# A change to a kernel

A Trainium2 kernel in raw Bass. Each change is traced through the code before it is run; then its result is given, and at the end why.

## The inputs

From the reference program:

~~~python
kernel_name = 'mk_decoder_postln_d1_seqx_r4_c6f8db'
~~~

The reference program's inputs, by name, type and shape:

~~~text
x: float32 [1, 2048, 256]
ctx_1024: float32 [1, 1601, 256]
L0_attn_Wq: float32 [256, 1024]
L0_attn_Wkv: float32 [256, 2048]
L0_attn_Wout: float32 [1024, 256]
L0_attn_b_out: float32 [256]
L0_attn_pos_emb: float32 [64, 64]
L0_xattn_Wq: float32 [256, 256]
L0_xattn_bq: float32 [256]
L0_xattn_Wk: float32 [256, 256]
L0_xattn_bk: float32 [256]
L0_xattn_Wv: float32 [256, 256]
L0_xattn_bv: float32 [256]
L0_xattn_Wo: float32 [256, 256]
L0_xattn_bo: float32 [256]
L0_ffn_U1: float32 [256, 64]
L0_ffn_V1: float32 [64, 1024]
L0_ffn_b1: float32 [1024]
L0_ffn_U2: float32 [1024, 64]
L0_ffn_V2: float32 [64, 256]
L0_ffn_b2: float32 [256]
~~~

## The kernel

This version passes the check below. Parts that the changes do not touch are left out, as marked.

~~~python
import concourse.bass as bass
from concourse import mybir
from contextlib import ExitStack
F32 = mybir.dt.float32
F32R = mybir.dt.float32r
I16 = mybir.dt.int16
I32 = mybir.dt.int32
ALU = mybir.AluOpType
ACT = mybir.ActivationFunctionType
AX = mybir.AxisListType
N, D = 2048, 256
H, C, T = 16, 64, 64
P = 128
NT = N // P
DC = D // P
BANK = 512
PAIRS = NT // 2
G = H * PAIRS
STEP = N // PAIRS
W = 176
# ... lines 21 to 31 stand in the diff
WINDOW0, WINDOW1 = 3, 6
FIRST = 4
LASTP = G - PAIRS
LASTV = G - NT
M = 1601
MT = (M + P - 1) // P
# ... lines 38 to 40 left out
def wait_apart(eng, sem, value, waited):
    eng.wait_ge(sem, value)
    eng.sem_inc(waited, 1)
def slots_before(g, late):
    if late:
        return SLOTS0 + SLOTS * LASTP + LATE_SLOTS * (g - LASTP)
    return SLOTS0 + SLOTS * g
class Slots:
    def __init__(self):
        self.last = [0, 1, 2, 3]
# ... lines 51 to 55 left out
def early_parts(A):
    flat = A["xT"][:, :, :].rearrange("p c n -> p (c n)")
# ... lines 58 to 62 left out
def load_early(eng, A, loaded):
    c, parts = A["ctx_1024"][0], early_parts(A)
    eng.dma_start(parts["cx"][:, 0:MT - 1, :],
                  c[0:(MT - 1) * P, :].rearrange("(t p) d -> p t d", p=P)).then_inc(loaded, 16)
    eng.dma_start(parts["cx"][0:MR, MT - 1, :], c[(MT - 1) * P:M, :]).then_inc(loaded, 16)
    eng.dma_start(parts["Wk2"], A["L0_xattn_Wk"].rearrange("(c p) n -> p c n", p=P)).then_inc(loaded, 16)
    for k in range(DC):
        eng.dma_start(parts["bk"][:, k:k + 1],
# ... lines 71 to 77 stand in the diff
        def pb(name, shape, dt=F32):
            return ctx.enter_context(nc.psum_tensor(name, shape, dt))
        def sem(name):
            return ctx.enter_context(nc.semaphore(name))
        xT = A["xT"]
        xv = sb("xv", [P, DC, P])
# ... lines 84 to 91 left out
        sums = sb("sums", [P, 2, 2])
        rowsum = sb("rowsum", [P, 2])
        q_far = sb("q_far", [P, P])
        k_near = sb("k_near", [C, 2, W + T])
        q_now = sb("q_now", [P, 2 * P])
        probs = sb("probs", [P, 2, N])
        probsT = sb("probsT", [P, 2, NT, P])
        table = sb("table", [P, T])
        tanh = sb("tanh", [P, 2, W])
        passed = sb("passed", [P, 2, W])
        near_table_in = sb("near_table_in", [P, 2, W])
        behind = sb("behind", [P, 2, W])
        cut = sb("cut", [P, 2, W])
        rnd = sb("rnd", [P, 2, W])
        frac = cut
        dist = sb("dist", [P, 2, W], I16)
        even = sb("even", [P, 2, W], I16)
        mask = sb("mask", [P, BITS, 2, W], I16)
        z = sb("z", [P, 2, 2, W])
# ... lines 111 to 117 stand in the diff
        mx = sb("mx", [P, 2, 4])
        nbias = sb("nbias", [P, 2])
        rsum = sb("rsum", [P, 2])
        Sc = pb("Sc", [P, 4 * BANK])
        rings = pb("rings", [P, 2, BANK])
# ... lines 123 to 126 left out
        near_win = rings[:, :, 0:W]
        near_E = rings[:, :, W:W + T]
        x_in = [sem(f"x_in{j}") for j in range(NT // 4)]
        pos_in = sem("pos_in")
        w_in = sem("w_in")
        xv_in = sem("xv_in")
        far_in = sem("far_in")
# ... lines 134 to 140 stand in the diff
        near_full = sem("near_full")
        near_out = sem("near_out")
        bank_full = sem("bank_full")
        exp_done = sem("exp_done")
        out_full = sem("out_full")
# ... lines 146 to 150 left out
        summed = sem("summed")
        dve_unit = sem("dve_unit")
        bias_ready = sem("bias_ready")
        rsum_done = sem("rsum_done")
        scanned = sem("scanned")
        shifted = sem("shifted")
        step_in = sem("step_in")
        rounded = sem("rounded")
        dist_in = sem("dist_in")
        z_in = sem("z_in")
        prod_done = sem("prod_done")
        corr_done = sem("corr_done")
        block = ctx.enter_context(nc.Block())
        UNIT = 3
        def queries(h, odd, block, unit=None):
            half = slice(0, C) if odd else slice(C, P)
            if unit is None:
                return qk[half, h % 2, int(odd), bass.ds(block // 2 * STEP, STEP)]
# ... lines 169 to 177 stand in the diff
            for j in range(NT // 4):
                sp.dma_start(xs[:, 4 * j:4 * j + 4, :],
                             x[0, 4 * j * P:4 * (j + 1) * P, :].rearrange("(t p) d -> p t d", p=P))\
                    .then_inc(x_in[j], 16)
            for half in range(2):
                sp.dma_start(cut[half * C:(half + 1) * C, 0, 0:T], pos[:, :]).then_inc(pos_in, 16)
            def load_far(g, odd):
                h, t = g // PAIRS, g % PAIRS
                for i in range(2):
                    rows = slice(0, C) if i else slice(C, P)
                    sp.dma_start(q_far[rows, :], queries(h, odd, t, i)).then_inc(far_in, 16)
            def load_near(h):
                sp.dma_start(k_near[:, h % 2, 0:W], qk[C:P, h % 2, 1, HALF - W:HALF]).then_inc(k_near_in, 16)
# ... lines 191 to 194 left out
            def weights(h, values=True):
                for part in range(2):
                    sp.dma_start(wqk[:, :, part * 2 * C:part * 2 * C + C],
                                 Wq[:, bass.ds(h * C, C)].rearrange("(c p) n -> p c n", p=P)).then_inc(w_in, 16)
                sp.dma_start(wqk[:, :, C:2 * C],
                             Wkv[:, bass.ds(h * C, C)].rearrange("(c p) n -> p c n", p=P)).then_inc(w_in, 16)
                if values:
                    sp.dma_start(wv[:, :, :],
                                 Wkv[:, bass.ds((h + 1) // 2 * 2 * C + H * C, 2 * C)]
                                 .rearrange("(c p) n -> p c n", p=P)).then_inc(w_in, 16)
            def load_tile(g):
                sp.dma_start(xv[:, :, :], xT[:, :, bass.ds((g % NT) * P, P)]).then_inc(xv_in, 16)
# ... lines 207 to 222 left out
            def body(g, odd, late=False, first=False, tile=True, far=True, head=False, near=False):
                base = slots_before(g, late)
                if far:
                    wait_apart(sp, near_full, g + 2, waited)
                    wait_apart(sp, slot_out, 8 + 2 * PAIRS if first else base - 4, waited)
# ... lines 228 to 234 left out
                wait_apart(sp, bank_full, g * 4 + 4, waited)
# ... lines 236 to 247 left out
            with sp.Fori(1, LASTV // PAIRS - 1) as h:
                body(h * PAIRS, False, head=True)
                body(h * PAIRS + 1, True, near=True)
                with sp.Fori(2, PAIRS, 2) as t:
# ... lines 252 to 256 left out
            with sp.Fori(LASTV - PAIRS + 2, LASTV, 2) as g:
# ... lines 258 to 262 left out
            with sp.Fori(LASTV + 2, LASTP, 2) as g:
                body(g, False, tile=False)
                body(g + 1, True, tile=False)
            sp.wait_ge(slot_full, slots_before(LASTP - 1, False) + Slots().values + 1)
            load_early(sp, A, A["ctx_in"])
            body(LASTP, False, late=True, tile=False, head=True)
            body(LASTP + 1, True, late=True, tile=False)
            with sp.Fori(LASTP + 2, G - 2, 2) as g:
                body(g, False, late=True, tile=False)
                body(g + 1, True, late=True, tile=False)
            body(G - 2, False, late=True, tile=False, far=False)
        @block.gpsimd
        def _(pool):
            nc.gpsimd.memset(fold[:, :], 0.0).then_inc(consts, 1)
            nc.gpsimd.memset(near_table_in[:, :, :], 0.0).then_inc(consts, 1)
            for half in range(2):
                pool.wait_ge(consts, 2 + half)
                nc.gpsimd.affine_select(out=fold[:, :], in_=fold[:, :], compare_op=ALU.not_equal, fill=1.0,
                                        base=-half * C, pattern=[[-1, C]], channel_multiplier=1).then_inc(consts, 1)
            pool.wait_ge(consts, 4)
            for odd in range(2):
                of_q, of_k = (slice(0, C), slice(C, P)) if odd else (slice(C, P), slice(0, C))
                nc.gpsimd.memset(qk_scale[of_q, odd:odd + 1], C ** -0.5).then_inc(consts, 1)
                nc.gpsimd.memset(qk_scale[of_k, odd:odd + 1], 1.0).then_inc(consts, 1)
            def start_table(c):
                pool.wait_ge(near_out, c * 2 + 2)
                if not (isinstance(c, int) and c == 0):
                    wait_apart(pool, corr_done, c, waited)
                nc.gpsimd.tensor_copy(z[:, 0, :, :], near_table_in[:, :, :]).then_inc(z_in, 1)
            def products(c):
# ... lines 293 to 304 stand in the diff
                act.wait_ge(slot_full, s + 1)
                nc.scalar.activation(xT[:, s % 2, s // 2 * BANK:(s // 2 + 1) * BANK], ring[s % 2][:, :],
                                     ACT.Copy).then_inc(slot_out, 1)
            act.wait_ge(consts, 8)
            act.wait_ge(dve_consts, 5)
            def project(s, odd, base, k, alone=False):
                h, b = s // PAIRS, (s + 7) % PAIRS
                act.wait_ge(slot_full, base + k + 1)
                nc.scalar.activation(qk[:, h % 2, int(odd), bass.ds(b // 2 * STEP, STEP)], ring[k % 2][:, 0:STEP],
                                     ACT.Copy, scale=qk_scale[:, int(odd):int(odd) + 1])\
                    .then_inc(slot_out, 2 if alone else 1)
            def first_values(s, base):
                act.wait_ge(slot_full, base + 2)
                nc.scalar.activation(V[:, 0:2, bass.ds(s * 2, 2), 0:C].rearrange("p e t c -> p t e c"),
                                     ring[1][:, 0:4 * C].rearrange("p (t e c) -> p t e c", c=C, e=2),
                                     ACT.Copy).then_inc(slot_out, 1)
            def values(g, base, k):
                act.wait_ge(slot_full, base + k + 1)
                nc.scalar.activation(V[:, bass.ds((g // NT + 1) % 2 * 2, 2), g % NT, 0:C],
                                     ring[k % 2][:, 0:2 * C].rearrange("p (e c) -> p e c", c=C),
                                     ACT.Copy).then_inc(slot_out, 1)
            def near_tanh(c):
                act.wait_ge(near_full, c + 1)
                nc.scalar.activation(tanh[:, :, :],
                                     near_win, ACT.Tanh, scale=-0.5).then_inc(near_out, 1)
# ... lines 330 to 336 stand in the diff
                                     bias=bias_rnd[:, :]).then_inc(rounded, 1)
            def distances(c):
                act.wait_ge(rounded, c + 1)
                nc.scalar.activation(dist[:, :, :], rnd[:, :, :], ACT.Identity, scale=2.0,
                                     bias=bias_dist[:, :]).then_inc(dist_in, 1)
            def near_table(c, first=False):
                if not first:
                    wait_apart(act, z_in, c, waited)
                nc.scalar.activation(near_table_in[:, :, W - T:W], near_E, ACT.Copy).then_inc(near_out, 1)
            for s in range(PAIRS):
                project(s, s % 2 == 0, 8 + s * 2, 0)
                first_values(s, 8 + s * 2)
                if s == WINDOW0:
                    near_tanh(0)
                    near_table(0, first=True)
# ... lines 352 to 365 left out
            def scale(g, u):
                h, t = g // PAIRS, g % PAIRS
                if u == 0:
                    act.wait_ge(rsum_done, g + 1)
                    wait_apart(act, turned, g + 1, waited)
                nc.scalar.activation(attn[:, t * 2 + u, bass.ds(h * C, C)], turns[:, u * C:(u + 1) * C], ACT.Copy,
                                     scale=rsum[:, u:u + 1]).then_inc(scaled, 1)
# ... lines 373 to 376 left out
            def exp_half(g, u, half):
                if half == 0:
                    act.wait_ge(bias_ready, g * 2 + u + 1)
                cols = slice(half * 2 * BANK, (half + 1) * 2 * BANK)
                nc.scalar.activation(probs[:, u, cols], Sc[:, cols], ACT.Exp, bias=nbias[:, u:u + 1],
                                     accum_out=sums[:, u, half:half + 1]).then_inc(exp_done, 1)
# ... lines 383 to 429 left out
        def _(pe):
# ... lines 431 to 461 left out
            def window(c, par):
                pe.wait_ge(far_in, c * 32 + 32)
                for i in range(2):
                    rows = slice(0, C) if i else slice(C, P)
                    keys = k_near[:, par, :] if i else qk[C:P, par, 1, HALF - W:QK]
                    last = nc.tensor.matmul(rings[:, i, 0:W + T], q_far[rows, :], keys,
                                            start=True, stop=True)
                last.then_inc(near_full, 1)
# ... lines 470 to 484 left out
            def logits(par, u, half):
                cols = slice(half * BANK, (half + 1) * BANK)
# ... lines 487 to 491 left out
                last.then_inc(bank_full, 1)
# ... lines 493 to 499 left out
            def outputs(g, base, slots, empty=True):
# ... lines 501 to 503 left out
                for t in range(NT):
                    if t % 4 == 0:
                        pe.wait_ge(slot_out, base + slots[t // 4] + 1)
                    half = t % 2 * C
# ... lines 508 to 518 left out
            def body(g, odd, par, late=False, first=False, proj=True, val=True, far=True, far_par=None,
# ... lines 520 to 525 left out
                if not first:
                    wait_apart(pe, exp_done, g * 4 - 1, waited)
                logits(par, 0, 0)
                if not first:
                    wait_apart(pe, exp_done, g * 4, waited)
# ... lines 531 to 537 left out
                if far:
                    wait_apart(pe, slot_out, base + at.now[0], waited)
                    window(g + 2, par if far_par is None else far_par)
                wait_apart(pe, exp_done, g * 4 + 1, waited)
                logits(par, 1, 0)
                wait_apart(pe, exp_done, g * 4 + 2, waited)
# ... lines 544 to 548 left out
                if not first:
# ... lines 550 to 555 left out
            def head(at, par, start=0, **kw):
# ... lines 557 to 559 left out
                with pe.Fori(2, PAIRS - 2, 2) as t:
                    body(at + t, False, par, **kw)
                    body(at + t + 1, True, par, **kw)
                if "late" in kw:
# ... lines 564 to 566 left out
            body(0, False, 0, first=True)
# ... lines 568 to 572 left out
            head(LASTP, 1, late=True, proj=False, val=False)
            body(G - 2, False, 1, late=True, proj=False, val=False, far=False)
            body(G - 1, True, 1, late=True, proj=False, val=False, far=False)
            base, at = slots_before(G, True), Slots()
            pe.wait_ge(exp_done, 4 * G)
            for n in range(4):
                transposes(1, base, at.last, n)
            outputs(G - 1, base, at.last)
            turns_of(G - 1)
# ... lines 582 to 588 stand in the diff
            dve.wait_ge(dve_consts, 5)
            dve.wait_ge(pos_in, 32)
            nc.vector.tensor_scalar(table[:, :], posx[:, ::-1], cut[:, 0, T - 1:T], float(C) ** 0.5,
                                    ALU.subtract, ALU.mult).then_inc(tabled, 1)
            dve.wait_ge(tabled, 1)
            for par in range(2):
# ... lines 595 to 630 stand in the diff
            def slopes(c):
                after(c, "shift 1")
                nc.vector.tensor_tensor(z[:, 1, :, 1:W], z[:, 0, :, 1:W], z[:, 0, :, 0:W - 1],
                                        ALU.subtract).then_inc(shifted, 1)
            def last_shift(c):
# ... lines 636 to 718 stand in the diff
                body(g)
            with dve.Fori(LASTP, G - 2) as g:
# ... lines 721 to 731 stand in the diff
        def pb(name, shape, dt=F32):
            return ctx.enter_context(nc.psum_tensor("all_" + name, shape, dt))
        def sem(name):
            return ctx.enter_context(nc.semaphore("all_" + name))
        satrow = sb("satrow", [P, 1])
        satone = sb("satone", [1, 1])
        flag = sb("flag", [1, 1], I32)
        xT = sb("xT", [P, DC, N])
# ... lines 740 to 743 left out
        qT = sb("qT", [C, N])
        kT = sb("kT", [C, N])
        V = sb("V", [P, NT, VW])
        q_now = sb("q_now", [C, P])
        posx = sb("posx", [C, T])
        table = sb("table", [C, T])
        etab = sb("etab", [P, T])
        slope = sb("slope", [P, T])
        probs = sb("probs", [P, N])
        rem = sb("rem", [P, N])
        piece = sb("piece", [P, N])
        enc = sb("enc", [P, N])
        ones = sb("ones", [P, N])
        probsT = sb("probsT", [P, NT, P])
        nbias = sb("nbias", [P, 1])
        rsum = sb("rsum", [P, 1])
        Sc = pb("Sc", [P, 4 * BANK])
# ... lines 761 to 764 left out
        sat_done = sem("sat_done")
        sat_turned = sem("sat_turned")
        flag_ready = sem("flag_ready")
# ... lines 768 to 782 left out
        exp_done = sem("exp_done")
        out_full = sem("out_full")
        rsum_done = sem("rsum_done")
# ... lines 786 to 792 left out
        def needed(eng):
            eng.wait_ge(flag_ready, 1)
            return eng.value_load(flag[0:1, 0:1], min_val=0, max_val=1)
        @block.sync
        def _(sp):
            with sp.If(needed(sp) > 0):
# ... lines 799 to 806 left out
                with sp.Fori(0, H) as h:
# ... lines 808 to 811 left out
                    for s in range(PAIRS):
                        wait_apart(sp, slot_full, h * HEAD + (X_SLOTS + 2 * (N // BANK) + s), waited)
                        sp.dma_start(xv[:, :, :], xT[:, :, s * 2 * P:(s + 1) * 2 * P]).then_inc(xv_in, 16)
        @block.scalar
        def _(act):
            with act.If(needed(act) > 0):
# ... lines 818 to 821 left out
                for s in range(X_SLOTS):
                    half, c = s // 4, s % 4 // 2
                    at = half * N // 2 + s % 2 * BANK
                    empty(s, s % 2, xT[:, c, at:at + BANK], ring[s % 2][:, :])
                with act.Fori(0, H) as h:
                    base = h * HEAD + X_SLOTS
                    for b in range(N // BANK):
                        empty(base + b, b % 2, qT[:, b * BANK:(b + 1) * BANK], ring[b % 2][0:C, :],
                              scale=C ** -0.5)
# ... lines 831 to 835 left out
                    with act.Fori(0, NT) as t:
                        u = h * NT + t
                        act.wait_ge(slot_out, h * HEAD + t * 4 + (X_SLOTS + PROJ))
                        nc.scalar.activation(q_now[:, :], qT[:, bass.ds(t * P, P)], ACT.Copy).then_inc(q_ready, 1)
                        act.wait_ge(logits_full, u + 1)
                        nc.scalar.activation(probs[:, :], Sc[:, :], ACT.Tanh, scale=0.5).then_inc(tanh_done, 1)
                        nc.scalar.activation(etab[:, :], tab[:, 0:T], ACT.Copy).then_inc(etab_done, 1)
                        act.wait_ge(bias_ready, u + 1)
                        nc.scalar.activation(probs[:, :], enc[:, :], ACT.Exp, bias=nbias[:, 0:1])\
                            .then_inc(exp_done, 1)
# ... lines 846 to 849 left out
        def _(pe):
            pe.wait_ge(sat_done, 1)
            nc.tensor.transpose(out[0:1, 0:P], satrow[:, 0:1], ident[:, :]).then_inc(sat_turned, 1)
            with pe.If(needed(pe) > 0):
                for s in range(X_SLOTS):
                    half, c = s // 4, s % 4 // 2
                    pe.wait_ge(x_in, 16 * half + 16)
# ... lines 857 to 864 left out
                with pe.Fori(0, H) as h:
                    base = h * HEAD + X_SLOTS
                    wait_apart(pe, w_in, h * 48 + 48, waited)
                    for n in range(2 * (N // BANK)):
# ... lines 869 to 884 left out
                    with pe.Fori(0, NT) as t:
                        u = h * NT + t
                        wait_apart(pe, q_ready, u + 1, waited)
                        for b in range(4):
                            nc.tensor.matmul(Sc[:, b * BANK:(b + 1) * BANK], q_now[:, :],
                                             kT[:, b * BANK:(b + 1) * BANK], start=True, stop=True)
                        nc.tensor.matmul(tab[:, 0:T], q_now[:, :], table[:, :], start=True, stop=True)\
                            .then_inc(logits_full, 1)
                        wait_apart(pe, exp_done, u + 1, waited)
                        for s in range(4):
                            wait_apart(pe, slot_out, h * HEAD + t * 4 + (X_SLOTS + PROJ + s - 1), waited)
                            for j in range(4):
                                lo = (4 * s + j) * P
                                last = nc.tensor.transpose(ring[s % 2][:, j * P:(j + 1) * P], probs[:, lo:lo + P],
                                                           ident[:, :])
# ... lines 900 to 903 left out
                                                    start=k == 0, stop=k == NT - 1)
                        last.then_inc(out_full, 1)
        @block.gpsimd
        def _(pool):
            with pool.If(needed(pool) > 0):
# ... lines 909 to 919 stand in the diff
                nc.vector.tensor_scalar(table[:, :], posx[:, :][:, ::-1], posx[:, T - 1:T], float(C) ** 0.5,
                                        ALU.subtract, ALU.mult).then_inc(consts, 1)
                nc.vector.memset(slope[:, :], 0.0).then_inc(consts, 1)
                dve.wait_ge(consts, 4)
                def after(u, n):
                    wait_apart(dve, stepped, u * STEPS + n, waited)
                with dve.Fori(0, H) as h:
                    with dve.Fori(0, NT) as t:
                        u = h * NT + t
                        wait_apart(dve, tanh_done, u + 1, waited)
                        nc.vector.tensor_tensor_scan(rem[:, ::-1], probs[:, ::-1], ones[:, :], 0.0,
                                                     ALU.add, ALU.add).then_inc(stepped, 1)
                        after(u, 1)
                        nc.vector.tensor_scalar(rem[:, :], rem[:, :], 2.0 * (T - 1), None,
                                                ALU.min).then_inc(stepped, 1)
                        wait_apart(dve, etab_done, u + 1, waited)
                        nc.vector.tensor_tensor(slope[:, 1:T], etab[:, 0:T - 1], etab[:, 1:T],
                                                ALU.subtract).then_inc(stepped, 1)
                        after(u, 3)
                        nc.vector.tensor_scalar(slope[:, 1:T], slope[:, 1:T], 0.5, None, ALU.mult)\
                            .then_inc(stepped, 1)
                        nc.vector.tensor_scalar(enc[:, :], rem[:, :], 0.0, etab[:, T - 1:T],
                                                ALU.mult, ALU.add).then_inc(stepped, 1)
                        after(u, 5)
                        with dve.Fori(0, T - 1) as p:
# ... lines 945 to 948 left out
                            nc.vector.scalar_tensor_tensor(enc[:, :], piece[:, :], slope[:, bass.ds(T - 1 - p, 1)],
                                                           enc[:, :], ALU.mult, ALU.add)
                            nc.vector.tensor_scalar(rem[:, :], rem[:, :], -2.0, None, ALU.add).then_inc(pieced, 1)
                            wait_apart(dve, pieced, at + 2, piece_waited)
                        nc.vector.tensor_tensor(enc[:, :], Sc[:, :], enc[:, :], ALU.add).then_inc(stepped, 1)
                        after(u, 6)
                        nc.vector.tensor_reduce(nbias[:, :], enc[:, :], AX.X, ALU.max, negate=True)\
                            .then_inc(bias_ready, 1)
                        wait_apart(dve, out_full, u + 1, waited)
                        nc.vector.reciprocal(rsum[:, :], out[:, C:VW]).then_inc(rsum_done, 1)
                        wait_apart(dve, rsum_done, u + 1, waited)
                        nc.vector.tensor_scalar(attn[:, t, bass.ds(h * C, C)], out[:, 0:C], rsum[:, 0:1],
                                                None, ALU.mult).then_inc(out_read, 1)
def cross_and_ffn(nc, A, out):
    with ExitStack() as ctx:
        def sb(name, shape, dt=F32):
            return ctx.enter_context(nc.sbuf_tensor(name, shape, dt))
        def pb(name, shape, dt=F32):
            return ctx.enter_context(nc.psum_tensor(name, shape, dt))
        def sem(name):
            return ctx.enter_context(nc.semaphore(name))
        ident, attn, started, waited = A["ident"], A["attn"], A["ident_ready"], A["waited"]
# ... lines 971 to 1018 left out
        half = sb("half", [P, 1])
        mx = sb("mx2", [P, 4])
        nbias = sb("nbias2", [P, 1])
        rs = sb("rs2", [P, 1])
        Sc = pb("Sc2", [P, 4 * BANK])
# ... lines 1024 to 1039 left out
        exp_done = sem("exp_done2")
# ... lines 1041 to 1077 left out
        def _(sp):
            for dst, name in ((Wv2, "L0_xattn_Wv"), (Wout, "L0_attn_Wout"),
                              (Wq2, "L0_xattn_Wq"), (Wo2, "L0_xattn_Wo"), (U1, "L0_ffn_U1"), (U2, "L0_ffn_U2")):
                sp.dma_start(dst[:, :, :], A[name].rearrange("(c p) n -> p c n", p=P)).then_inc(loaded, 16)
            sp.dma_start(V1[0:R, :], A["L0_ffn_V1"]).then_inc(loaded, 16)
            sp.dma_start(V1[R:R + 1, :], A["L0_ffn_b1"].rearrange("(a n) -> a n", a=1)).then_inc(loaded, 16)
            sp.dma_start(V2[:, :], A["L0_ffn_V2"]).then_inc(loaded, 16)
            for k in range(DC):
                sp.dma_start(bq[:, k:k + 1],
                             A["L0_xattn_bq"][k * P:(k + 1) * P].rearrange("(p a) -> p a", a=1)).then_inc(loaded, 16)
# ... lines 1088 to 1091 left out
            def load(t):
                sp.dma_start(at[:, :], attn[:, t, :]).then_inc(at_in, 16)
                sp.dma_start(xin[:, :], A["x"][0, bass.ds(t * P, P), :]).then_inc(xin_in, 16)
            def store(t):
                wait_apart(sp, res_done, t + 1, waited)
                sp.dma_start(out[0, bass.ds(t * P, P), :], res[:, :]).then_inc(stored, 16)
# ... lines 1098 to 1113 left out
        def _(pool):
            nc.gpsimd.memset(half[:, :], -0.5).then_inc(const2, 1)
# ... lines 1116 to 1121 left out
            def inverse_deviation(k, norm):
                wait_apart(pool, var_done, k + 1, waited)
                nc.gpsimd.tensor_scalar(ve[:, norm:norm + 1], mv[:, norm, 1:2], EPS, 1.0,
                                        ALU.add, ALU.mult).then_inc(eps_done, 1)
# ... lines 1126 to 1128 left out
            def input_residual(t):
# ... lines 1130 to 1133 left out
                nc.gpsimd.tensor_tensor(xb[:, :], xin[:, :], b_out[:, :], ALU.add).then_inc(xb_done, 1)
            def body(t, X=True, Z=True):
                s = numbered(NORM, ("X" if X else "") + ("Z" if Z else ""))
                base = at_iteration(NORM, t, 0)
                if Z:
                    inverse_deviation(base + s["x2"], 1)
                    pool.wait_ge(x2_done, t)
                    nc.gpsimd.tensor_tensor(x2b[:, :], x2[:, :], b2[:, :], ALU.add).then_inc(x2b_done, 1)
# ... lines 1142 to 1157 left out
            nc.gpsimd.tensor_tensor(x2b[:, :], x2[:, :], b2[:, :], ALU.add).then_inc(x2b_done, 1)
            inverse_deviation(base + 1, 2)
        @block.scalar
        def _(act):
# ... lines 1162 to 1180 left out
            def body(t, stages):
# ... lines 1182 to 1194 left out
                if "Y" in stages:
                    act.wait_ge(bias_ready, t + 1)
                    nc.scalar.activation(pr[:, :], Sc[:, 0:M], ACT.Exp, bias=nbias[:, 0:1]).then_inc(exp_done, 1)
# ... lines 1198 to 1228 left out
        def _(pe):
# ... lines 1230 to 1264 left out
            def body(t, stages):
# ... lines 1266 to 1296 left out
                X, Y, Z = (q in stages for q in "XYZ")
# ... lines 1298 to 1300 left out
                if Y:
                    if not (isinstance(t, int) and t == 0):
                        pe.wait_ge(exp_done, t)
# ... lines 1304 to 1331 left out
                if Y:
                    pe.wait_ge(exp_done, t + 1)
# ... lines 1334 to 1398 left out
        def _(dve):
            def norm(k, mk, which, y, residual, dst, signal):
                dve.wait_ge(misc_full, mk + 1)
                nc.vector.tensor_tensor(y[:, :], misc[:, 0:D], residual, ALU.add).then_inc(misc_read, 1)
# ... lines 1403 to 1406 left out
            def scaled(k, which, y, dst, signal):
                dve.wait_ge(rstd_done, k + 1)
                nc.vector.tensor_scalar(dst[:, :], y[:, :], mv[:, which, 0:1], rstd[:, which:which + 1],
                                        ALU.subtract, ALU.mult).then_inc(signal, 1)
            def body(t, stages):
                X, Y, Z = (q in stages for q in "XYZ")
# ... lines 1413 to 1423 left out
                if Y:
# ... lines 1425 to 1428 left out
                    nc.vector.tensor_reduce(nbias[:, 0:1], mx[:, :], AX.X, ALU.max, negate=True)\
                        .then_inc(bias_ready, 1)
                if X:
                    dve.wait_ge(xb_done, t + 2)
                    norm(base + s["x1"], base + s["x1"], 0, y1, xb[:, :], x1, x1_done)
                    if not (isinstance(t, int) and t < 0):
                        dve.wait_ge(x1b_done, t + 1)
                    scaled(base + s["x1"], 0, y1, x1, x1_done)
                if Y:
# ... lines 1438 to 1440 left out
                    nc.vector.scalar_tensor_tensor(cn[:, :], acc[:, 0:D], rs[:, 0:1], bv[:, :],
                                                   ALU.mult, ALU.add).then_inc(cn_done, 1)
                if Z:
                    dve.wait_ge(x2b_done, t)
                    norm(base + s["x3"], base + s["x3"], 2, y3, x2b[:, :], res, res_done)
                    if not (isinstance(t, int) and t == 1):
                        dve.wait_ge(stored, (t - 1) * 16)
                    scaled(base + s["x3"], 2, y3, res, res_done)
            def bank_max(b):
                lo, w = MB[b]
                nc.vector.tensor_reduce(mx[:, b:b + 1], Sc[:, lo:lo + w], AX.X, ALU.max).then_inc(maxed, 1)
            dve.wait_ge(loaded, LOADS * 16)
            body(-1, "X")
            body(0, "XY")
            body(1, "XYZ")
            with dve.Fori(2, NT - 1) as t:
# ... lines 1457 to 1459 left out
def layer(nc, A, out):
    ctx = ExitStack()
    with ctx:
        def sb(name, shape, dt=F32):
            return ctx.enter_context(nc.sbuf_tensor(name, shape, dt))
        A["attn"] = sb("attn", [P, NT, H * C])
# ... lines 1466 to 1472 stand in the diff
            @block.gpsimd
            def _(pool):
                nc.gpsimd.memset(ident[:, :], 0.0).then_inc(ident_ready, 1)
                pool.wait_ge(ident_ready, 1)
                nc.gpsimd.affine_select(out=ident[:, :], in_=ident[:, :], compare_op=ALU.not_equal, fill=1.0,
                                        base=0, pattern=[[-1, P]], channel_multiplier=1).then_inc(ident_ready, 1)
        attention(nc, A)
        general_attention(nc, A)
        cross_and_ffn(nc, A, out)
# ... lines 1482 to 1484 left out
def kernel(**inputs):
# ... lines 1486 to 1495 left out
    out = nc.dram_tensor("out_0_dram", (1, N, D), _mybir.dt.float32, kind="ExternalOutput").ap()
# ... lines 1497 to 1499 left out
~~~

## The check

Each version is built for the chip and then run in the instruction-level simulator with its race detector on. The run must end, and the outputs must be finite and agree with the reference within bounds. A version can fail by a data race, a semaphore race, a deadlock, NaN or inf, wrong values, a read of memory that it has not written, or a refusal by the build. The simulator fills memory that was never written with NaN and refuses most reads of bytes that still belong to an earlier tile.

## Change 1, to the kernel above

~~~diff
--- before.py
+++ after.py
@@ -21,11 +21,11 @@
 BITS = 7
 VW = C + 1
 RND = 1.5 * 2.0 ** 23
-TO_STEPS = 0.5 - 2.0 ** -23
+TO_STEPS = 1.0 - 2.0 ** -22
 TAIL = N - W
 HALF = N // 2
 QK = HALF + T
-SATURATED = -(2.0 * (W - T + 1) - 1.0)
+SATURATED = (W - T + 1) - 0.5
 SLOTS0 = 8 + 2 * PAIRS - 4
 SLOTS = 10
 LATE_SLOTS = 8
@@ -71,7 +71,7 @@
                       A["L0_xattn_bk"][k * P:(k + 1) * P].rearrange("(p a) -> p a", a=1)).then_inc(loaded, 16)
 def attention(nc, A):
     x, Wq, Wkv, pos = A["x"], A["L0_attn_Wq"], A["L0_attn_Wkv"], A["L0_attn_pos_emb"]
-    ident, attn, satmin, started, waited = A["ident"], A["attn"], A["satmin"], A["ident_ready"], A["waited"]
+    ident, attn, furthest_all, started, waited = A["ident"], A["attn"], A["furthest_all"], A["ident_ready"], A["waited"]
     with ExitStack() as ctx:
         def sb(name, shape, dt=F32):
             return ctx.enter_context(nc.sbuf_tensor(name, shape, dt))
@@ -111,7 +111,7 @@
         prod = sb("prod", [P, 2, W])
         corr = prod
         zeros = sb("zeros", [P, W])
-        bias_one = sb("bias_one", [P, 1])
+        bias_half = sb("bias_half", [P, 1])
         bias_rnd = sb("bias_rnd", [P, 1])
         bias_dist = sb("bias_dist", [P, 1])
         posx = cut[:, 0, 0:T]
@@ -134,7 +134,7 @@
         now_in = sem("now_in")
         consts = sem("consts")
         dve_consts = sem("dve_consts")
-        ramped = sem("ramped")
+        compared = sem("compared")
         tabled = sem("tabled")
         slot_full = sem("slot_full")
         slot_out = sem("slot_out")
@@ -169,9 +169,8 @@
             return qk[half, h % 2, int(odd), bass.ds(block // 2 * STEP + unit * P, P)]
         SCANS = ["scan 0", "scan 1"]
         SC = len(SCANS)
-        CHAIN = (["even"] + [f"mask {b}" for b in reversed(range(BITS))] + ["fractions"]
-                 + [f"shift {b}" for b in reversed(range(1, BITS))]
-                 + ["slopes", "last shift"])
+        CHAIN = ["mask 6", "even", "mask 5", "shift 6", "mask 4", "shift 5", "mask 3", "shift 4", "mask 2",
+                 "shift 3", "fractions", "shift 2", "mask 1", "mask 0", "shift 1", "slopes", "last shift"]
         CH = len(CHAIN)
         @block.sync
         def _(sp):
@@ -293,12 +292,27 @@
                 pool.wait_ge(shifted, c * CH + CH)
                 nc.gpsimd.tensor_tensor(prod[:, :, 1:W], frac[:, :, 1:W], z[:, 1, :, 1:W],
                                         ALU.mult).then_inc(prod_done, 1)
+            def corrections(c):
+                wait_apart(pool, prod_done, c + 1, waited)
+                nc.gpsimd.tensor_tensor(corr[:, :, 1:W], prod[:, :, 1:W], z[:, 0, :, 1:W],
+                                        ALU.add).then_inc(corr_done, 1)
+            def furthest(c):
+                wait_apart(pool, scanned, c * SC + SC, waited)
+                nc.gpsimd.tensor_copy(furthest_all[:, bass.ds(c * 2, 2)], behind[:, :, 0]).then_inc(compared, 1)
             pool.wait_ge(dve_consts, 5)
+            furthest(0)
             start_table(0)
             products(0)
-            with pool.Fori(1, G) as c:
+            corrections(0)
+            furthest(1)
+            with pool.Fori(1, G - 1) as c:
                 start_table(c)
                 products(c)
+                corrections(c)
+                furthest(c + 1)
+            start_table(G - 1)
+            products(G - 1)
+            corrections(G - 1)
         @block.scalar
         def _(act):
             for s in range(8):
@@ -330,7 +344,7 @@
             def steps(c):
                 act.wait_ge(near_out, c * 2 + 1)
                 nc.scalar.activation(passed[:, :, :], tanh[:, :, :], ACT.Identity,
-                                     bias=bias_one[:, :]).then_inc(step_in, 1)
+                                     scale=0.5, bias=bias_half[:, :]).then_inc(step_in, 1)
             def positions(c):
                 act.wait_ge(scanned, c * SC + SC)
                 nc.scalar.activation(rnd[:, :, :], behind[:, :, :], ACT.Identity, scale=TO_STEPS,
@@ -582,7 +596,7 @@
         @block.vector
         def _(dve):
             nc.vector.memset(zeros[:, :], 0.0).then_inc(dve_consts, 1)
-            nc.vector.memset(bias_one[:, :], 1.0).then_inc(dve_consts, 1)
+            nc.vector.memset(bias_half[:, :], 0.5).then_inc(dve_consts, 1)
             nc.vector.memset(bias_rnd[:, :], RND).then_inc(dve_consts, 1)
             nc.vector.memset(bias_dist[:, :], -2.0 * RND).then_inc(dve_consts, 1)
             nc.vector.memset(z[:, :, :, :], 0.0).then_inc(dve_consts, 1)
@@ -595,36 +609,33 @@
                 nc.vector.tensor_copy(k_near[:, par, W:W + T], table[0:C, :])
                 last = nc.vector.tensor_copy(qk[C:P, par, 1, HALF:QK], table[C:P, :])
             last.then_inc(tabled, 1)
-            nc.vector.memset(satmin[:, :], 1e30).then_inc(ramped, 1)
             def after_scan(c, step):
                 wait_apart(dve, scanned, c * SC + (SCANS.index(step) + 1), waited)
             def after(c, step):
                 wait_apart(dve, shifted, c * CH + (CHAIN.index(step) + 1), waited)
             def scan_positions(c):
                 dve.wait_ge(step_in, c + 1)
+                if not (isinstance(c, int) and c == 0):
+                    wait_apart(dve, compared, c, waited)
                 for i in range(2):
-                    nc.vector.tensor_tensor_scan(behind[:, i, ::-1], passed[:, i, ::-1], zeros[:, :], -1.0,
+                    nc.vector.tensor_tensor_scan(behind[:, i, ::-1], passed[:, i, ::-1], zeros[:, :], -0.5,
                                                  ALU.add, ALU.add).then_inc(scanned, 1)
-            def saturation(c):
-                after_scan(c, "scan 1")
-                nc.vector.scalar_tensor_tensor(satmin[:, :], behind[:, :, 0], -1.0, satmin[:, :],
-                                               ALU.mult, ALU.min).then_inc(ramped, 1)
-            def masks(c):
-                dve.wait_ge(dist_in, c + 1)
+            def mask_of(c, b):
+                nc.vector.tensor_scalar(mask[:, b, :, :], dist[:, :, :], 2 << b, None,
+                                        ALU.bitwise_and).then_inc(shifted, 1)
+            def evens(c):
                 nc.vector.tensor_scalar(even[:, :, :], dist[:, :, :], (4 << BITS) - 4, 1,
                                         ALU.bitwise_and, ALU.bitwise_or).then_inc(shifted, 1)
-                for b in reversed(range(BITS)):
-                    nc.vector.tensor_scalar(mask[:, b, :, :], dist[:, :, :], 2 << b, None,
-                                            ALU.bitwise_and).then_inc(shifted, 1)
             def fractions(c):
                 after(c, "even")
-                nc.vector.tensor_tensor(frac[:, :, :], behind[:, :, :], even[:, :, :],
-                                        ALU.subtract).then_inc(shifted, 1)
+                nc.vector.scalar_tensor_tensor(frac[:, :, :], even[:, :, :], -0.5, behind[:, :, :],
+                                               ALU.mult, ALU.add).then_inc(shifted, 1)
             def shift(c, b):
-                top = b == BITS - 1
-                after(c, "fractions" if top else f"shift {b + 1}")
-                if top:
+                if b == BITS - 1:
+                    after(c, f"mask {b}")
                     wait_apart(dve, z_in, c + 1, waited)
+                else:
+                    after(c, "mask 1" if b == 1 else f"shift {b + 1}")
                 k = W - (1 << b)
                 nc.vector.copy_predicated(z[:, 0, :, 0:k], mask[:, b, :, 0:k],
                                           z[:, 0, :, 1 << b:W]).then_inc(shifted, 1)
@@ -636,83 +647,71 @@
                 after(c, "slopes")
                 nc.vector.copy_predicated(z[:, 1, :, 1:W - 1], mask[:, 0, :, 1:W - 1],
                                           z[:, 1, :, 2:W]).then_inc(shifted, 1)
-            def corrections(c):
-                dve.wait_ge(prod_done, c + 1)
-                nc.vector.scalar_tensor_tensor(corr[:, :, 1:W], prod[:, :, 1:W], 0.5, z[:, 0, :, 1:W],
-                                               ALU.mult, ALU.add).then_inc(corr_done, 1)
+            def first_shifts(c):
+                dve.wait_ge(dist_in, c + 1)
+                mask_of(c, 6)
+                evens(c)
+                mask_of(c, 5)
+                shift(c, 6)
+                mask_of(c, 4)
+                shift(c, 5)
+                mask_of(c, 3)
+                shift(c, 4)
+                mask_of(c, 2)
+                shift(c, 3)
+                fractions(c)
+                shift(c, 2)
+                mask_of(c, 1)
+                mask_of(c, 0)
             def half_max(g, u, half):
                 dve.wait_ge(bank_full, g * 4 + (u * 2 + half + 1))
-                nc.vector.tensor_reduce(mx[:, u, half:half + 1], Sc[:, half * HALF:(half + 1) * HALF], AX.X,
-                                        ALU.max).then_inc(dve_unit, 1)
-            def add_window(g, u):
-                dve.wait_ge(bank_full, g * 4 + (u * 2 + 2))
-                dve.wait_ge(corr_done, g + 1)
-                nc.vector.tensor_tensor(Sc[:, TAIL + 1:N], Sc[:, TAIL + 1:N], corr[:, u, 1:W],
-                                        ALU.add).then_inc(dve_unit, 1)
-            def window_max(g, u):
-                dve.wait_ge(dve_unit, g * 2 * UNIT + (u * UNIT + 2))
-                half_max(g, u, 1)
+                cols = slice(HALF, TAIL + 1) if half else slice(0, HALF)
+                nc.vector.tensor_reduce(mx[:, u, half:half + 1], Sc[:, cols], AX.X, ALU.max).then_inc(dve_unit, 1)
+            def window(g, u):
+                wait_apart(dve, corr_done, g + 1, waited)
+                nc.vector.tensor_tensor_reduce(Sc[:, TAIL + 1:N], Sc[:, TAIL + 1:N], corr[:, u, 1:W], 1.0, -3.0e38,
+                                               ALU.add, ALU.max, mx[:, u, 2:3]).then_inc(dve_unit, 1)
             def bias(g, u):
                 dve.wait_ge(dve_unit, g * 2 * UNIT + (u * UNIT + UNIT))
-                nc.vector.tensor_reduce(nbias[:, u:u + 1], mx[:, u, 0:2], AX.X, ALU.max,
+                nc.vector.tensor_reduce(nbias[:, u:u + 1], mx[:, u, 0:3], AX.X, ALU.max,
                                         negate=True).then_inc(bias_ready, 1)
+            def add_halves(g):
+                dve.wait_ge(exp_done, g * 4 + 4)
+                nc.vector.tensor_reduce(rowsum[:, :], sums[:, :, :], AX.X, ALU.add).then_inc(summed, 1)
             def invert(g, used=True):
-                wait_apart(dve, summed, g * 2 + 2, waited)
+                wait_apart(dve, summed, g + 1, waited)
                 if used:
                     wait_apart(dve, scaled, g * 2, waited)
                 nc.vector.reciprocal(rsum[:, :], rowsum[:, :]).then_inc(rsum_done, 1)
-            def add_halves(g, u):
-                dve.wait_ge(exp_done, g * 4 + u * 2 + 2)
-                nc.vector.tensor_tensor(rowsum[:, u:u + 1], sums[:, u, 0:1], sums[:, u, 1:2],
-                                        ALU.add).then_inc(summed, 1)
             def body(g, late=False, first=False, second=False, chain=True, scan=True):
                 c = g + 1
-                base = slots_before(g, late)
                 half_max(g, 0, 0)
                 if not first:
-                    corrections(g)
-                add_window(g, 0)
-                window_max(g, 0)
+                    add_halves(g - 1)
+                half_max(g, 0, 1)
+                window(g, 0)
                 bias(g, 0)
-                if not first:
-                    add_halves(g - 1, 1)
                 if chain:
-                    masks(c)
+                    first_shifts(c)
+                half_max(g, 1, 0)
+                half_max(g, 1, 1)
+                window(g, 1)
+                bias(g, 1)
                 if chain:
-                    fractions(c)
-                    for b in reversed(range(2, BITS)):
-                        shift(c, b)
-                half_max(g, 1, 0)
-                add_window(g, 1)
-                window_max(g, 1)
-                bias(g, 1)
+                    shift(c, 1)
                 if not first:
                     invert(g - 1, used=not second)
                 if scan:
                     scan_positions(c + 1)
                 if chain:
-                    shift(c, 1)
-                if scan:
-                    saturation(c + 1)
-                if chain:
                     slopes(c)
-                if not scan:
-                    dve.wait_ge(rsum_done, g)
-                add_halves(g, 0)
-                if chain:
                     last_shift(c)
-            dve.wait_ge(ramped, 1)
             scan_positions(0)
-            saturation(0)
-            masks(0)
-            fractions(0)
-            for b in reversed(range(1, BITS)):
-                shift(0, b)
+            first_shifts(0)
+            shift(0, 1)
             slopes(0)
             last_shift(0)
-            corrections(0)
             scan_positions(1)
-            saturation(1)
             body(0, first=True)
             body(1, second=True)
             with dve.Fori(2, LASTP) as g:
@@ -721,11 +720,12 @@
                 body(g, late=True)
             body(G - 2, late=True, scan=False)
             body(G - 1, late=True, chain=False, scan=False)
-            add_halves(G - 1, 1)
+            dve.wait_ge(rsum_done, G - 1)
+            add_halves(G - 1)
             invert(G - 1)
 def general_attention(nc, A):
     x, Wq, Wkv, pos = A["x"], A["L0_attn_Wq"], A["L0_attn_Wkv"], A["L0_attn_pos_emb"]
-    ident, attn, satmin, waited = A["ident"], A["attn"], A["satmin"], A["waited"]
+    ident, attn, furthest_all, waited = A["ident"], A["attn"], A["furthest_all"], A["waited"]
     with ExitStack() as ctx:
         def sb(name, shape, dt=F32):
             return ctx.enter_context(nc.sbuf_tensor("all_" + name, shape, dt))
@@ -909,11 +909,11 @@
                 nc.gpsimd.memset(V[:, :, C:VW], 1.0).then_inc(consts, 1)
         @block.vector
         def _(dve):
-            nc.vector.tensor_reduce(satrow[:, :], satmin[:, :], AX.X, ALU.min).then_inc(sat_done, 1)
+            nc.vector.tensor_reduce(satrow[:, :], furthest_all[:, :], AX.X, ALU.max).then_inc(sat_done, 1)
             dve.wait_ge(sat_turned, 1)
-            nc.vector.tensor_reduce(satone[:, :], out[0:1, 0:P], AX.X, ALU.min).then_inc(sat_done, 1)
+            nc.vector.tensor_reduce(satone[:, :], out[0:1, 0:P], AX.X, ALU.max).then_inc(sat_done, 1)
             dve.wait_ge(sat_done, 2)
-            nc.vector.tensor_scalar(flag[:, :], satone[:, :], SATURATED, None, ALU.is_lt).then_inc(flag_ready, 1)
+            nc.vector.tensor_scalar(flag[:, :], satone[:, :], SATURATED, None, ALU.is_gt).then_inc(flag_ready, 1)
             with dve.If(needed(dve) > 0):
                 nc.vector.memset(ones[:, :], 1.0).then_inc(consts, 1)
                 dve.wait_ge(pos_in, 16)
@@ -1466,7 +1466,7 @@
         A["xT"] = sb("xT", [P, DC, N])
         A["ctx_in"] = ctx.enter_context(nc.semaphore("ctx_in"))
         A["ident"] = ident = sb("ident", [P, P])
-        A["satmin"] = sb("satmin", [P, 2])
+        A["furthest_all"] = sb("furthest_all", [P, 2 * G])
         A["waited"] = ctx.enter_context(nc.semaphore("waited"))
         A["ident_ready"] = ident_ready = ctx.enter_context(nc.semaphore("ident_ready"))
         with nc.Block() as block:
~~~

### Trace

1. The hunks, in order.
 - TO_STEPS and SATURATED constants change.
 - `satmin` becomes `furthest_all`, and `bias_one` becomes `bias_half`.
 - Semaphore `ramped` becomes `compared`.
 - CHAIN is reordered.
 - Pool gains `corrections` and `furthest`.
 - ACT `steps` gets scale 0.5.
 - DVE: the memset value; scan start −0.5; `saturation` gone; masks split into `mask_of`/`evens`; `fractions` on `scalar_tensor_tensor`; `first_shifts`; `half_max` columns; `window` on `tensor_tensor_reduce`; one `add_halves` per g; a new body order.
 - The general part reduces by max and compares with `is_gt`.
 - `furthest_all` is `[P, 2 * G]`.

2. Constants. G = 16·8 = 128. `passed` was tanh+1 and is now 0.5·tanh+0.5, exactly half. The scan start −1 becomes −0.5, so `behind` halves exactly. TO_STEPS doubles to 1 − 2^-22, so `rnd` is unchanged. `frac` is −0.5·even + behind, half the old one, and the correction drops its 0.5. The old flag was −behind < −225; the new one is behind > 113 − 0.5 = 112.5, half of 225. The values agree.

3. Does CHAIN match the increments? `first_shifts` issues mask 6 (1), even (2), mask 5 (3), shift 6 (4), mask 4 (5), shift 5 (6), mask 3 (7), shift 4 (8), mask 2 (9), shift 3 (10), fractions (11), shift 2 (12), mask 1 (13), mask 0 (14). The body adds shift 1 (15), slopes (16), last shift (17). CH = 17, in the same order.

4. Are the masks landed before use? The Trainium skill (Vector page) warns that a same-engine read after write needs a semaphore. Shift 6 waits for 1 (mask 6) and for `z_in`. Shift 5 waits for 4, covering mask 5 at 3; shift 4 waits for 6, mask 4 at 5; shift 3 waits for 8, mask 3 at 7; shift 2 waits for 10, mask 2 at 9. Shift 1 waits for 13, covering shift 2 and mask 1. Slopes wait for 15; the last shift waits for 16, covering mask 0 at 14. Fractions wait for 2. Each read has its wait.

5. Pool order. `furthest(0)` waits scanned 2, from `scan_positions(0)`, the first DVE chain work, which has no `compared` wait at c = 0. Then `start_table(0)` gives z_in 1, `products(0)` needs shifted 17, `corrections(0)` needs prod_done 1, and `furthest(1)` needs scanned 4. On DVE, `scan_positions(1)` needs compared 1, already given. Middle trip c: `furthest(c)` precedes `start_table(c)`, whose z_in c+1 is awaited by shift 6 in `first_shifts(c)`, so compared c+1 is met before `scan_positions(c+1)`. Last: the loop ends at c = 126 with `furthest(127)`; body(125) issues `scan_positions(127)`. Then `products(127)` needs 128·17, from body(126). No cycle.

6. Who writes `furthest_all`? c = 0, 1 outside the loop and 2..127 inside: 256 columns, all written before the later reduce, which follows the end of the attention block. The growth is 1016 bytes. The left-out declarations prevent a full space total.

7. Is `behind` overwritten under a reader? Its readers are ACT `positions(c)`, Pool `furthest(c)` and DVE `fractions(c)`. `scan_positions(c+1)` waits compared c+1; dist_in c+1 was awaited at the start of `first_shifts(c)`. `bias(g, 1)` waits dve_unit for instructions issued after `fractions`; in the prologue slopes wait for 15. Pool cannot be overrun.

8. `corr` is `prod`: can `products(c+1)` overwrite it while `window(c, 1)` reads? `products(c+1)` waits shifted (c+1)·17 + 17, the last shift issued in body(c) after `bias(c, 1)`. That bias waits dve_unit c·6 + 6, which includes `window(c, 1)`. That orders them. Pool's in-place add is elementwise, and `start_table(c)` waits corr_done c before touching `z[:, 0]` or the next `prod`.

9. `frac` and `z[:, 1]` against the Pool: `fractions(g+1)` follows `window(g, 0)`, which waits corr_done g+1, after `products(g)` and `corrections(g)`. For `dist`, ACT rewrites it only after positions(c+1), which waits for a scan issued after mask 0 has completed. Ordered.

10. Maxima. `slice(HALF, TAIL + 1)` is 1024..1872, 849 columns; `window` covers 1873..2047, 175 columns, matching `corr[:, u, 1:W]`. Three dve_unit increments per u equal UNIT. `mx[:, u, 2:3]` is written by the reduction and read after the bias wait for all three. Bank 3 is full because `half_max(g, u, 1)` awaited bank_full g·4+u·2+2 just before. PE rewrites these banks only after exp_done, which needs this bias.

11. Is `tensor_tensor_reduce` legal? It has one PSUM input, one SBUF input, an fp32 PSUM output and an SBUF accumulator; the PSUM page of the Trainium skill allows one PSUM tensor input on VectorE. The Trainium skill does not say whether this operation is accepted with an add/max pair. Scale 1.0 and start −3.0e38 are finite.

12. `add_halves`: in body g it waits exp_done g·4, both rows of g−1, and writes both `rowsum` columns. `summed` rises by one per g; `invert(g−1)` waits for g. ACT writes `sums` for g only after bias_ready 2g+1, issued after `add_halves(g−1)` and with a dve_unit wait on the later `half_max`. Does `add_halves(g)` overwrite `rowsum` while `invert(g−1)` reads? The last shift waits for slopes, issued after invert. body(127) has no chain, but `dve.wait_ge(rsum_done, G - 1)` waits for 127, given by `invert(126)`. That closes the tail. exp_done g·4 is reachable, since bias_ready 2g came in body g−1.

13. Removed waits: `ramped` only guarded `satmin`, now gone. `bias_half` is the second memset; ACT waits dve_consts 5 before using it. The printed lines keep no use of `bias_one`, `satmin` or `ramped`.

14. Weighing: no printed place leaves an access unordered, a count unmet or a value changed. The riskiest new access is `products(c+1)` writing the bytes of `corr` after `window(c, 1)`; the dve_unit wait in `bias(c, 1)` followed by the shifted wait closes it. The remaining doubt is builder acceptance of `tensor_tensor_reduce`. The forecast is that the version will pass.

Verdict before the run: it passes the check (chance of passing: 80 in 100).

### Result

The version passed the check. It also gave the right result on a Trainium2 chip.

## Why change 1 passed

A near version failed with a data race:

~~~text
RaceCondition: Single-core race (core 0)
READ(mask) without proper synchronization with prior op WRITE(mask) which is DVE instruction #25, but this READ is only synchronized with DVE instructions through #24.
Prior Instruction I-14141 : DVE TensorScalarPtr out=[dt.int16@mask_set+352:[[2464, 128], [1, 352]]] in=[dt.int16@dist_set:[[352, 128], [1, 352]], 4] op0=AluOpType.bitwise_and reverse0=False op1=AluOpType.bypass reverse1=False apply_transpose=False is_tensor_scalar_addr=False is_scalar_tensor_tensor=False is_tensor_tensor_scan=False negate_second_output=False  update:S[shifted]++1
[cut]
~~~

From that version to this one:

~~~diff
--- before.py
+++ after.py
@@ -636,5 +636,5 @@
                     wait_apart(dve, z_in, c + 1, waited)
                 else:
-                    after(c, f"shift {b + 1}")
+                    after(c, "mask 1" if b == 1 else f"shift {b + 1}")
                 k = W - (1 << b)
                 nc.vector.copy_predicated(z[:, 0, :, 0:k], mask[:, b, :, 0:k],
@@ -669,5 +669,5 @@
                 nc.vector.tensor_reduce(mx[:, u, half:half + 1], Sc[:, cols], AX.X, ALU.max).then_inc(dve_unit, 1)
             def window(g, u):
-                dve.wait_ge(corr_done, g + 1)
+                wait_apart(dve, corr_done, g + 1, waited)
                 nc.vector.tensor_tensor_reduce(Sc[:, TAIL + 1:N], Sc[:, TAIL + 1:N], corr[:, u, 1:W], 1.0, -3.0e38,
                                                ALU.add, ALU.max, mx[:, u, 2:3]).then_inc(dve_unit, 1)
@@ -691,6 +691,4 @@
                 half_max(g, 0, 1)
                 window(g, 0)
-                if not first:
-                    invert(g - 1, used=not second)
                 bias(g, 0)
                 if chain:
@@ -702,4 +700,6 @@
                 if chain:
                     shift(c, 1)
+                if not first:
+                    invert(g - 1, used=not second)
                 if scan:
                     scan_positions(c + 1)
@@ -721,4 +721,5 @@
             body(G - 2, late=True, scan=False)
             body(G - 1, late=True, chain=False, scan=False)
+            dve.wait_ge(rsum_done, G - 1)
             add_halves(G - 1)
             invert(G - 1)
~~~

The risky spot is mask 1 feeding `shift(0, 1)`. The new CHAIN puts "shift 2" at 12, "mask 1" at 13 and "mask 0" at 14. In the prologue `first_shifts(0)` is followed at once by `shift(0, 1)`, with nothing between. `after(c, "mask 1" if b == 1 else f"shift {b + 1}")` waits for 13, which covers the mask and, before it, shift 2.

Hunk 1 shows the near version waiting there on "shift 2", hence 12. Its message gives a write at `mask_set+352`. One mask is 2·176 = 352 elements, so that is mask 1. DVE instructions before the chain number 5 memsets, 1 `tensor_scalar`, 4 copies and 2 scans, 12 in all. Mask 1 is therefore #25 and shift 2 is #24, exactly the "only synchronized … through #24". The printed part of the message omits the reader, which is very likely the prologue's `copy_predicated`.

The rule comes from the message and the Trainium skill's Vector page: a same-engine read after write on VectorE, with no explicit drain between, needs a wait that covers the writer. In the loop `bias(g, 1)` already waits for reductions issued after mask 1. The kernel before the change issued every mask before "fractions", and its first shift waited for that.

The trace in hindsight. Step 4 decided the case: "Shift 1 waits for 13, covering shift 2 and mask 1", which is the dependency the near version lacked; step 3's positions recount correctly to 17. Step 14 ranked the reuse of `corr` as riskiest. That order does hold through the `dve_unit` and `shifted` waits, but the near failure lay in mask 1. The result settles step 11's doubt about `tensor_tensor_reduce` with add and max, which built and ran correctly, on the chip as well. It also settles step 6's space total, which rested on left-out declarations.

To carry over. When a chain counted by one semaphore is reordered on VectorE, recompute for every reader the position of each producer and check that its wait reaches the latest one, especially in a prologue where no other wait falls between.
